# A change to a kernel

A Trainium2 kernel in raw Bass. Each change is traced through the code before it is run; then its result is given, and at the end why.

## The inputs

From the reference program:

~~~python
kernel_name = 'mk_gnn_preln_d2_gnn_r32_ea6f09'
~~~

The reference program's inputs, by name, type and shape:

~~~text
x: float32 [128, 768]
src: int32 [2048]
dst: int32 [2048]
edge_attr_256: float32 [2048, 256]
L0_gnn_Wn: float32 [768, 768]
L0_gnn_bn: float32 [768]
L0_gnn_We: float32 [768, 256]
L0_gnn_be: float32 [768]
L0_gnn_W1: float32 [3, 768, 1536]
L0_gnn_b1: float32 [3, 768]
L0_gnn_ln_g: float32 [3, 768]
L0_gnn_ln_b: float32 [3, 768]
L0_gnn_W2: float32 [3, 768, 768]
L0_gnn_b2: float32 [3, 768]
L0_gnn_Wqkv: float32 [2304, 768]
L0_gnn_bqkv: float32 [2304]
L0_gnn_Wo: float32 [768, 768]
L0_gnn_bo: float32 [768]
L1_gnn_W: float32 [64, 64]
L1_gnn_attn_l: float32 [1, 12, 64]
L1_gnn_attn_r: float32 [1, 12, 64]
L1_gnn_W_res: float32 [64, 64]
~~~

## The kernel

This version passes the check below. Parts that the changes do not touch are left out, as marked.

~~~python
from contextlib import ExitStack
import concourse.bass as bass
from concourse import mybir
ALU = mybir.AluOpType
# ... lines 5 to 10 stand in the diff
D = 768
DE = 256
E = 2048
L = 3
C = D // 128
HC = C // 2
HF = D // 2
ET = E // 128
NH0, DH0 = 8, 96
NH1, DH1 = 12, 64
QG = HF // DH0
ZG = 4
NG = NH1 // ZG
EPS = 1e-5
# ... lines 25 to 40 stand in the diff
            return ctx.enter_context(nc.sbuf_tensor(name, shape, dt))
        def sem(name):
            return ctx.enter_context(nc.semaphore(name))
        banks = [ctx.enter_context(nc.psum_tensor(f"bank{i}", [128, 512], F32)) for i in range(8)]
        ring = sb("ring", [128, SLOTS, GU, HF])
        we_sb = sb("we_sb", [128, DE // 128, D])
        wo_slot = GROUPS % SLOTS
        wo_slots = -(-NH0 * D // (GU * HF))
# ... lines 49 to 55 stand in the diff
            for s in shape[1:]:
                size *= s
            words = size if dt == F32 else (size + 1) // 2
            flat = shared[0:shape[0], taken[when]:taken[when] + words]
            taken[when] += words
            if dt != F32:
                flat = flat.bitcast(dt)[:, 0:size]
            if len(shape) == 3:
                return flat.rearrange("p (a b) -> p a b", a=shape[1])
            if len(shape) == 4:
# ... lines 66 to 97 stand in the diff
        rstd = sb("rstd", [128, 1])
# ... lines 99 to 106 stand in the diff
        kT = sb("kT", [DH0, 2, QG, 128])
        top = sb("top", [128, 2, QG])
        ntop = sb("ntop", [128, 2, QG])
        probs = share("late", [128, 2, QG, 128])
# ... lines 111 to 119 stand in the diff
        vlr = sb("vlr", [128, C * 2 * NH1])
        a_parts = sb("a_parts", [96, 128], BF16)
        a_mid = sb("a_mid", [2 * NH1, 128], BF16)
# ... lines 123 to 145 stand in the diff
        bias_split = sem("bias_split")
        ef_psum, count_psum, vlr_psum = sem("ef_psum"), sem("count_psum"), sem("vlr_psum")
        ef_ready, count_ready, vlr_ready = sem("ef_ready"), sem("count_ready"), sem("vlr_ready")
        wbd_zero = sem("wbd_zero")
        edge_psum, edge_ready = sem("edge_psum"), sem("edge_ready")
# ... lines 151 to 158 stand in the diff
        score_psum, top_ready, exp_ready = sem("score_psum"), sem("top_ready"), sem("exp_ready")
        probs_ready, probsT_psum, probsT_ready = sem("probs_ready"), sem("probsT_psum"), sem("probsT_ready")
        attn_psum, attn_ready = sem("attn_psum"), sem("attn_ready")
        o_psum = sem("o_psum")
        a_psum, a_ready = sem("a_psum"), sem("a_ready")
        ft_psum, ft_ready, res_ready = sem("ft_psum"), sem("ft_ready"), sem("res_ready")
# ... lines 165 to 196 stand in the diff
                cs = slice(g * ZG * DH1, (g + 1) * ZG * DH1)
                sp.dma_start(out[:, cs], y[:, cs]).then_inc(stored, 16)
            sp.wait_ge(stored, 16 * NG)
        @block.gpsimd
        def _(pool):
# ... lines 202 to 222 stand in the diff
                    pool.wait_ge(pool_c, n)
                    nc.gpsimd.affine_select(out=t[:], in_=t[:], compare_op=ALU.not_equal, fill=1.0,
                                            base=-32 * part - off, pattern=[[-1, NH1], [0, 128]],
                                            channel_multiplier=1).then_inc(pool_c, 1)
# ... lines 227 to 256 stand in the diff
            def xhat_turn(n):
                for c in range(C):
                    if c % HC == 0:
                        pe.wait_ge(xhat_ready, 2 * n + c // HC + 1)
                    mm = pe.transpose(banks[4 + c // HC][:, c % HC * 128:(c % HC + 1) * 128],
                                      xhat[:, c * 128:(c + 1) * 128], ident[:])
                    if c % HC == HC - 1:
                        mm.then_inc(xhatT_psum, 1)
            def nodes_turn(ver, half):
                pe.wait_ge(nodes_ready, 2 * ver + half + 1)
                for c in range(half * HC, (half + 1) * HC):
# ... lines 268 to 349 stand in the diff
                    pe.wait_ge(qkT_ready, i - 1)
                for h in range(QG):
                    mm = pe.transpose(banks[4 + i % 2][0:DH0, h * 128:(h + 1) * 128],
# ... lines 353 to 366 left out
            def attend(g):
# ... lines 368 to 372 left out
                mm.then_inc(attn_psum, 1)
            def project_out(half, g):
# ... lines 375 to 407 stand in the diff
                pe.wait_ge(hT_ready, C * (1 + L) + c + 1)
                mm = pe.matmul(banks[0][0:2 * NH1, 0:128], vlr[:, c * 2 * NH1:(c + 1) * 2 * NH1], hT[:, c, :],
                               start=c == 0, stop=c == C - 1)
            mm.then_inc(a_psum, 1)
# ... lines 412 to 414 left out
            for c in range(C):
                o = banks[1 + c // 2][:, c % 2 * 256:c % 2 * 256 + 256]
# ... lines 417 to 423 stand in the diff
                bank = banks[zb[g]]
                hs = slice(g * ZG, (g + 1) * ZG)
# ... lines 426 to 428 left out
                for h in range(ZG):
                    mm = pe.matmul(bank[:, h * 128:(h + 1) * 128], sel_l[:, g * ZG + h, :], a_parts[:],
# ... lines 431 to 461 stand in the diff
                    rs = slice(half * DH1, (half + 1) * DH1)
                    act.dma_start(wbd[rs, t, rs], gat_wt[t]).then_inc(in_wbd, 16)
# ... lines 464 to 466 left out
            def turned_relu(n, l=None):
                for c in range(C):
                    if c % HC == 0:
                        act.wait_ge(xhatT_psum, 2 * n + c // HC + 1)
                    src = banks[4 + c // HC][:, c % HC * 128:(c % HC + 1) * 128]
# ... lines 472 to 502 stand in the diff
            def exps(g):
                act.wait_ge(top_ready, g + 1)
                for h in range(QG):
                    ins = nc.scalar.activation(probs[:, g, h, :], banks[6 + g][:, h * 128:(h + 1) * 128], ACT.Exp,
                                               bias=ntop[:, g, h:h + 1], scale=SCALE,
                                               accum_out=psum_[:, g, h:h + 1])
                ins.then_inc(exp_ready, 1)
# ... lines 510 to 522 stand in the diff
            for b in range(NG):
                act.wait_ge(ft_psum, b + 1)
                src = banks[1 + b][:].rearrange("p (c t h o) -> p c t h o", c=2, t=2, h=2)
# ... lines 526 to 534 left out
        def _(dve):
            links = [0]
            def link(ins):
                links[0] += 1
                ins.then_inc(vchain, 1)
# ... lines 540 to 551 stand in the diff
                V.bn_aggr(mv[:], stats[:].rearrange("p a b -> p (a b)")).then_inc(stats_ready, 1)
            def normalise(n, halves):
                dve.wait_ge(std_ready, n + 1)
                link(V.reciprocal(rstd[:], std[:]))
# ... lines 556 to 582 stand in the diff
            for half in range(2):
                rs = slice(half * DH1, (half + 1) * DH1)
                for t in range(2):
# ... lines 586 to 614 stand in the diff
            def qkT_out(i):
                dve.wait_ge(qkT_psum, i + 1)
                V.tensor_copy((qT if i % 2 == 0 else kT)[:, i // 2, :, :],
                              banks[4 + i % 2][0:DH0, :].rearrange("p (h n) -> p h n", h=QG)).then_inc(qkT_ready, 1)
# ... lines 619 to 622 left out
            def divide(g):
                dve.wait_ge(exp_ready, g + 1)
                link(V.reciprocal(prec[:, g, :], psum_[:, g, :]))
                V.tensor_tensor(probs[:, g, :, :], probs[:, g, :, :],
                                prec[:, g, :].unsqueeze(2).to_broadcast([128, QG, 128]), ALU.mult).then_inc(probs_ready, 1)
            def attn_out(g):
# ... lines 629 to 640 stand in the diff
            attn_out(1)
# ... lines 642 to 646 left out
            aggregate_stats()
# ... lines 648 to 654 stand in the diff
            V.tensor_copy(a_parts[32:32 + R, :], a_rest[:])
            link(V.tensor_copy(a_mid[:], a_rest[:]))
            V.tensor_tensor(a_parts[64:64 + R, :], a_rest[:], a_mid[:], ALU.subtract).then_inc(a_ready, 1)
# ... lines 658 to 693 left out
def kernel(**inputs):
    import numpy as np
# ... lines 696 to 710 stand in the diff
        "idx": np.stack([a["src"].reshape(128, ET), a["dst"].reshape(128, ET)], 1),
        "ef": a["edge_attr_256"].reshape(128, ET, DE),
# ... lines 713 to 721 stand in the diff
    }
# ... lines 723 to 729 left out
~~~

## The check

Each version is built for the chip and then run in the instruction-level simulator with its race detector on. The run must end, and the outputs must be finite and agree with the reference within bounds. A version can fail by a data race, a semaphore race, a deadlock, NaN or inf, wrong values, a read of memory that it has not written, or a refusal by the build. The simulator fills memory that was never written with NaN and refuses most reads of bytes that still belong to an earlier tile.

## Change 1, to the kernel above

~~~diff
--- before.py
+++ after.py
@@ -5,6 +5,7 @@
 ACT = mybir.ActivationFunctionType
 AX = mybir.AxisListType
 F32 = mybir.dt.float32
+F32R = mybir.dt.float32r
 BF16 = mybir.dt.bfloat16
 I32 = mybir.dt.int32
 N = 128
@@ -25,16 +26,23 @@
 SCALE = DH0 ** -0.5
 SLOPE = 0.2
 MASKED = -1e30
-GU = 6
+JU = 3
+GU = 2 * JU
 SLOTS = 8
-U_N = 2 * C
-U_1 = 4 * C
-U_L = U_1 + U_N
-GROUPS = (U_N + L * U_L + 6 * C) // GU
-BIAS = {"n": 0, "1": D, "2": D + L * D, "qkv": D + 2 * L * D, "o": 4 * D + 2 * L * D}
+JSLOTS = 4
+G_N = 2
+G_1, G_2 = 4, 2
+G_L = G_1 + G_2
+G_QKV = 6
+GROUPS = G_N + L * G_L + G_QKV
+J_L = 2 * G_1
+JOBS = [(G_N + l * G_L + i // 2, i % 2) for l in range(L) for i in range(J_L)]
+JOBS += [(GROUPS - G_QKV + i // 2, i % 2) for i in range(2 * G_QKV)]
+BIAS = {"n": (0, 0), "1": (0, D), "2": (32, 0), "o": (32, L * D), "qkv": (64, 0)}
+BW = (L + 1) * D
 BT = 5 * D + 2 * L * D
 BR = BT // 128
-def build(nc, x, idx, ef, wstream, we, wo, biases, be, ln_cols, gat_w, gat_wt, gat_attn, out):
+def build(nc, x, idx, ef, wstream, we, wo, biases, cols_in, gat_w, gat_wt, gat_attn, out):
     ctx = ExitStack()
     with ctx:
         def sb(name, shape, dt=F32):
@@ -49,7 +57,7 @@
         assert wo_slot + wo_slots <= SLOTS
         wo_sb = ring[0:DH0].rearrange("p s u f -> p (s u f)")[
             :, wo_slot * GU * HF:wo_slot * GU * HF + NH0 * D].rearrange("p (h f) -> p h f", h=NH0)
-        shared = sb("shared", [128, ET * DE + ET * 128 + ET * 64 + (ET * 129 + 1) // 2])
+        shared = sb("shared", [128, ET * DE + ET * 128 + ET * 64 + ET * 64])
         taken = {"early": 0, "late": 0}
         def share(when, shape, dt=F32):
             size = 1
@@ -66,32 +74,38 @@
                 return flat.rearrange("p (a b c) -> p a b c", a=shape[1], b=shape[2])
             return flat
         ef_sb = share("early", [128, ET, DE])
+        late_at = [(wo_slot + wo_slots) * GU * HF]
+        def late(shape):
+            size = shape[1] * (shape[2] if len(shape) == 3 else 1)
+            flat = ring[0:shape[0]].rearrange("p s u f -> p (s u f)")[:, late_at[0]:late_at[0] + size]
+            late_at[0] += size
+            assert late_at[0] <= SLOTS * GU * HF
+            return flat if len(shape) == 2 else flat.rearrange("p (a b) -> p a b", a=shape[1])
+        w_hi = sb("w_hi", [128, JSLOTS, JU, HF], F32R)
+        w_lo = sb("w_lo", [128, JSLOTS, JU, HF], F32R)
         x_sb = sb("x_sb", [128, D])
         idx_sb = sb("idx_sb", [128, 2, ET], I32)
         idxf = sb("idxf", [128, 2, ET])
-        iota = sb("iota", [128, 128])
+        iota = sb("iota", [128, 128], BF16)
         ident = sb("ident", [128, 128])
         identb = sb("identb", [128, 128], BF16)
-        ones3 = sb("ones3", [3, 128], BF16)
-        onesc = sb("onesc", [128, 1], BF16)
+        ones = sb("ones", [128, 128], BF16)
         eps = sb("eps", [128, 1])
         oh_dst = share("early", [128, ET, 128])
         oh_dstb = share("early", [128, ET, 128], BF16)
-        oh_srcb = share("early", [128, ET, 129], BF16)
+        oh_srcb = share("early", [128, ET, 128], BF16)
         ef_sumT = sb("ef_sumT", [128, DE // 128, 128])
         countT = sb("countT", [128, 128])
-        degree = sb("degree", [128, 1])
+        degree = sb("degree", [128, 128])
         diag = sb("diag", [128, 128])
         mixT = sb("mixT", [128, 128])
         mask = sb("mask", [128, 128], BF16)
-        degree_row = sb("degree_row", [1, 128])
-        be_sb = sb("be_sb", [1, D])
         edgeT = sb("edgeT", [128, C, 128])
-        cols = sb("cols", [128, 2, L * C])
+        cols = sb("cols", [128, 2 * L + 1, C])
         bias_sb = sb("bias_sb", [BR, 128])
         bias_p = sb("bias_p", [BR, 3, 128], BF16)
         bias_r = sb("bias_r", [BR, 2, 128])
-        brow = sb("brow", [3, BT], BF16)
+        brow = sb("brow", [64 + 3, BW], BF16)
         stats = sb("stats", [128, 2, 6])
         mv = sb("mv", [128, 2])
         std = sb("std", [128, 1])
@@ -99,8 +113,11 @@
         xhat = sb("xhat", [128, D])
         hT = sb("hT", [128, C, 128])
         nodes = sb("nodes", [128, D])
-        nodesT = sb("nodesT", [128, C, 128])
-        aggT = sb("aggT", [128, C, 128])
+        nodesT_hi = sb("nodesT_hi", [128, C, 128], F32R)
+        nodesT_lo = sb("nodesT_lo", [128, C, 128], F32R)
+        agg = xhat[:].rearrange("p (c n) -> p c n", c=C)
+        aggT_hi = sb("aggT_hi", [128, C, 128], F32R)
+        aggT_lo = sb("aggT_lo", [128, C, 128], F32R)
         qk = share("late", [128, 4, HF])
         v = share("late", [128, 2, HF])
         qT = sb("qT", [DH0, 2, QG, 128])
@@ -111,9 +128,9 @@
         psum_ = sb("psum_", [128, 2, QG])
         prec = sb("prec", [128, 2, QG])
         probsT = share("late", [128, 2, QG, 128])
-        attnT = sb("attnT", [DH0, NH0, 128])
+        attnT = late([DH0, NH0, 128])
         xn = sb("xn", [128, D])
-        x1 = sb("x1", [128, D])
+        x1 = late([128, D])
         w2x = sb("w2x", [DH1, 128])
         attn_lr = sb("attn_lr", [DH1, 2 * NH1])
         wbd = sb("wbd", [128, 2, 128])
@@ -123,23 +140,24 @@
         a_rest = sb("a_rest", [2 * NH1, 128])
         sel_l = sb("sel_l", [96, NH1, 128], BF16)
         sel_r = sb("sel_r", [96, NH1, 128], BF16)
-        ft = sb("ft", [128, NH1, DH1 + 1])
-        res = sb("res", [128, NH1, DH1])
+        ft = late([128, NH1, DH1 + 1])
+        res = late([128, NH1, DH1])
         zl = share("late", [128, NH1, 128])
         nzm = sb("nzm", [128, NH1])
         w = share("late", [128, NH1, 128])
-        wT = sb("wT", [128, NH1, 128])
+        wT = late([128, NH1, 128])
         den = sb("den", [128, NH1])
         rden = sb("rden", [128, NH1])
-        agg1 = sb("agg1", [128, NH1, DH1])
-        y = sb("y", [128, D])
+        agg1 = late([128, NH1, DH1])
+        y = late([128, D])
         in_x, in_idx, in_we, in_wo, in_small, in_bias, in_brow, in_gat, in_wbd = map(
             sem, ["in_x", "in_idx", "in_we", "in_wo", "in_small", "in_bias", "in_brow", "in_gat", "in_wbd"])
         in_ef = [sem(f"in_ef{i}") for i in range(4)]
         in_slot = [sem(f"in_slot{i}") for i in range(SLOTS)]
-        own_used = sem("own_used")
+        hi_ready, lo_ready, job_used = sem("hi_ready"), sem("lo_ready"), sem("job_used")
         pool_c = sem("pool_c")
         consts = sem("consts")
+        ft_ones = sem("ft_ones")
         sels = sem("sels")
         vchain, achain = sem("vchain"), sem("achain")
         onehot_f, onehot_b = sem("onehot_f"), sem("onehot_b")
@@ -151,8 +169,9 @@
         stats_ready, std_ready, xhat_ready = sem("stats_ready"), sem("std_ready"), sem("xhat_ready")
         xhatT_psum, hT_ready = sem("xhatT_psum"), sem("hT_ready")
         nodes_psum, nodes_ready = sem("nodes_psum"), sem("nodes_ready")
-        nodesT_psum, nodesT_ready = sem("nodesT_psum"), sem("nodesT_ready")
+        nodesT_psum, nodesT_hi_ready, nodesT_lo_ready = sem("nodesT_psum"), sem("nodesT_hi_ready"), sem("nodesT_lo_ready")
         agg_psum, agg_ready = sem("agg_psum"), sem("agg_ready")
+        agg_hi_ready, agg_lo_ready = sem("agg_hi_ready"), sem("agg_lo_ready")
         h1_psum = sem("h1_psum")
         qkv_psum, qkv_ready = sem("qkv_psum"), sem("qkv_ready")
         qkT_psum, qkT_ready = sem("qkT_psum"), sem("qkT_ready")
@@ -165,32 +184,33 @@
         z_psum, zl_ready, nzm_ready, w_ready = sem("z_psum"), sem("zl_ready"), sem("nzm_ready"), sem("w_ready")
         wT_psum, wT_ready = sem("wT_psum"), sem("wT_ready")
         gagg_psum, y_ready, stored = sem("gagg_psum"), sem("y_ready"), sem("stored")
-        def unit(u):
-            return ring[:, u // GU % SLOTS, u % GU, :]
-        assert GU == C
+        def unit(g, i):
+            return ring[:, g % SLOTS, i, :]
         last_use = [(nodes_psum, 1), (nodes_psum, 2)]
         for l in range(L):
-            for half in range(2):
-                last_use += [(own_used, 2 * l + half + 1), (h1_psum, 2 * l + half + 1)]
+            last_use += [(lo_ready, J_L * l + 2 * i + 2) for i in range(G_1)]
             last_use += [(nodes_psum, 2 * l + 3), (nodes_psum, 2 * l + 4)]
-        last_use += [(qkv_psum, i + 1) for i in range(6)]
+        last_use += [(lo_ready, J_L * L + 2 * i + 2) for i in range(G_QKV)]
         def bank3(b, n):
             return banks[b][:, 0:n * 128].rearrange("p (c n) -> p c n", c=n)
         block = ctx.enter_context(nc.Block())
         @block.sync
         def _(sp):
-            sp.dma_start(idx_sb[:], idx).then_inc(in_idx, 16)
-            for i in range(4):
-                sp.dma_start(ef_sb[:, 4 * i:4 * i + 4, :], ef[:, 4 * i:4 * i + 4, :]).then_inc(in_ef[i], 16)
-                if i == 0:
-                    sp.dma_start(x_sb[:], x).then_inc(in_x, 16)
-            for g in range(GROUPS):
+            def load(g):
                 if g >= SLOTS:
                     sp.wait_ge(*last_use[g - SLOTS])
                 sp.dma_start(ring[:, g % SLOTS, :, :], wstream[g]).then_inc(in_slot[g % SLOTS], 16)
-                if g == U_N // GU - 1:
-                    sp.dma_start(we_sb[:], we).then_inc(in_we, 16)
-            sp.wait_ge(*last_use[GROUPS - SLOTS + wo_slots - 1])
+            sp.dma_start(idx_sb[:], idx).then_inc(in_idx, 16)
+            sp.dma_start(x_sb[:], x).then_inc(in_x, 16)
+            for g in range(G_N + 2):
+                load(g)
+            for i in range(4):
+                sp.dma_start(ef_sb[:, 4 * i:4 * i + 4, :], ef[:, 4 * i:4 * i + 4, :]).then_inc(in_ef[i], 16)
+            sp.dma_start(we_sb[:], we).then_inc(in_we, 16)
+            for g in range(G_N + 2, GROUPS):
+                load(g)
+            for i in range(wo_slots):
+                sp.wait_ge(*last_use[GROUPS - SLOTS + i])
             sp.dma_start(wo_sb[:], wo).then_inc(in_wo, 16)
             for g in range(NG):
                 sp.wait_ge(y_ready, g + 1)
@@ -202,21 +222,18 @@
             nc.gpsimd.iota(iota[:], [[1, 128]], base=0, channel_multiplier=0,
                            allow_small_or_imprecise_dtypes=True).then_inc(consts, 1)
             nc.gpsimd.memset(ident[:], 0.0).then_inc(pool_c, 1)
-            nc.gpsimd.memset(oh_srcb[:, :, 128:129], 1.0).then_inc(consts, 1)
-            nc.gpsimd.memset(ones3[:], 1.0).then_inc(consts, 1)
-            nc.gpsimd.memset(onesc[:], 1.0).then_inc(consts, 1)
+            nc.gpsimd.memset(ones[:], 1.0).then_inc(consts, 1)
             nc.gpsimd.memset(eps[:], EPS).then_inc(consts, 1)
             pool.wait_ge(pool_c, 1)
             nc.gpsimd.affine_select(out=ident[:], in_=ident[:], compare_op=ALU.not_equal, fill=1.0, base=0,
                                     pattern=[[-1, 128]], channel_multiplier=1).then_inc(consts, 1)
             nc.gpsimd.memset(wbd[:], 0.0).then_inc(wbd_zero, 1)
             nc.gpsimd.memset(vlr[:], 0.0).then_inc(wbd_zero, 1)
-            pool.wait_ge(consts, 6)
+            pool.wait_ge(consts, 4)
             nc.gpsimd.tensor_copy(identb[:], ident[:]).then_inc(sels, 1)
             nc.gpsimd.memset(sel_l[:], 0.0).then_inc(pool_c, 1)
             nc.gpsimd.memset(sel_r[:], 0.0).then_inc(pool_c, 1)
             nc.gpsimd.memset(a_parts[:], 0.0).then_inc(sels, 1)
-            nc.gpsimd.memset(ft[:, :, DH1:DH1 + 1], 1.0).then_inc(sels, 1)
             n = 3
             for part in range(3):
                 for t, off in ((sel_l, 0), (sel_r, NH1)):
@@ -227,30 +244,43 @@
                     n += 1
             pool.wait_ge(pool_c, n)
             nc.gpsimd.memset(den[:], 0.0).then_inc(sels, 1)
+            pool.wait_ge(bias_split, 3)
+            for p in range(3):
+                r = 0
+                for q, rows in ((0, (L + 1) * C), (32, (L + 1) * C), (64, L * C)):
+                    pool.dma_start(brow[q + p:q + p + 1, 0:rows * 128].rearrange("o (r n) -> o r n", n=128),
+                                  bias_p[r:r + rows, p, :]).then_inc(in_brow, 16)
+                    r += rows
+            pool.wait_ge(lo_ready, len(JOBS))
+            nc.gpsimd.memset(ft[:, :, DH1:DH1 + 1], 1.0).then_inc(ft_ones, 1)
         @block.tensor
         def _(pe):
-            def weights(u):
-                if u % GU == 0:
-                    g = u // GU
-                    pe.wait_ge(in_slot[g % SLOTS], 16 * (g // SLOTS + 1))
-            def bias(bank, at, stop=False):
-                pe.matmul(bank[:, 0:HF], ones3[:], brow[:, at:at + HF], start=True, stop=stop)
-            pe.wait_ge(consts, 6)
-            for j in range(ET):
-                if j % 4 == 0:
-                    pe.wait_ge(onehot_f, j // 4 + 1)
-                    pe.wait_ge(in_ef[j // 4], 16)
-                for k in range(2):
-                    mm = pe.matmul(banks[k][:, 0:128], ef_sb[:, j, k * 128:(k + 1) * 128], oh_dst[:, j, :],
-                                   start=j == 0, stop=j == ET - 1)
-            mm.then_inc(ef_psum, 1)
+            def landed(g):
+                pe.wait_ge(in_slot[g % SLOTS], 16 * (g // SLOTS + 1))
+            def bias(bank, name, at, stop=False):
+                p, c = BIAS[name]
+                return pe.matmul(bank[:, 0:HF], ones[p:p + 3, :], brow[p:p + 3, c + at:c + at + HF],
+                                 start=False, stop=stop)
+            def products(bank, j, his, los, start, act_lo):
+                js = j % JSLOTS
+                pe.wait_ge(hi_ready, j + 1)
+                for i in range(JU):
+                    pe.matmul(bank[:, 0:HF], his[i], w_hi[:, js, i, :], start=start and i == 0, stop=False)
+                pe.wait_ge(lo_ready, j + 1)
+                for i in range(JU):
+                    pe.matmul(bank[:, 0:HF], his[i], w_lo[:, js, i, :], start=False, stop=False)
+                pe.wait_ge(*act_lo)
+                for i in range(JU):
+                    mm = pe.matmul(bank[:, 0:HF], los[i], w_hi[:, js, i, :], start=False, stop=False)
+                mm.then_inc(job_used, 1)
+            pe.wait_ge(consts, 4)
             pe.wait_ge(onehot_b, 2)
             for j in range(ET):
-                pe.matmul(banks[6][:, 0:128], oh_srcb[:, j, 0:128], oh_dstb[:, j, :], start=j == 0, stop=j == ET - 1)
+                pe.matmul(banks[6][:, 0:128], oh_srcb[:, j, :], oh_dstb[:, j, :], start=j == 0, stop=j == ET - 1)
             for j in range(ET):
-                pe.matmul(banks[7][:, 0:129], oh_dstb[:, j, :], oh_srcb[:, j, :], start=j == 0, stop=j == ET - 1)
+                pe.matmul(banks[7][:, 0:128], oh_dstb[:, j, :], oh_srcb[:, j, :], start=j == 0, stop=j == ET - 1)
             for j in range(ET):
-                mm = pe.matmul(banks[2][0:1, 0:128], onesc[:], oh_dstb[:, j, :], start=j == 0, stop=j == ET - 1)
+                mm = pe.matmul(banks[2][:, 0:128], ones[:], oh_dstb[:, j, :], start=j == 0, stop=j == ET - 1)
             mm.then_inc(count_psum, 1)
             pe.wait_ge(in_gat, 48)
             pe.matmul(banks[3][:, 0:2 * NH1], w2x[:], attn_lr[:], start=True, stop=True).then_inc(vlr_psum, 1)
@@ -268,82 +298,87 @@
                     mm = pe.transpose(banks[4 + half][:, c % HC * 128:(c % HC + 1) * 128],
                                       nodes[:, c * 128:(c + 1) * 128], ident[:])
                 mm.then_inc(nodesT_psum, 1)
-            def nodes_product(ver, u0, at):
+            def nodes_product(ver, g0, name, at):
                 for half in range(2):
                     if ver == 0:
                         pe.wait_ge(count_ready, 4)
                         pe.wait_ge(vlr_ready, 4)
                     bank = banks[2 + half]
-                    bias(bank, at + half * HF)
+                    landed(g0 + half)
                     for k in range(C):
-                        u = u0 + half * C + k
-                        weights(u)
                         pe.wait_ge(hT_ready, C * ver + k + 1)
                         if half == 1 and k == HC:
                             nodes_turn(ver, 0)
-                        mm = pe.matmul(bank[:, 0:HF], hT[:, k, :], unit(u), start=False, stop=k == C - 1)
+                        if k == C - 1:
+                            pe.wait_ge(in_brow, 144)
+                            bias(bank, name, at + half * HF)
+                        mm = pe.matmul(bank[:, 0:HF], hT[:, k, :], unit(g0 + half, k), start=k == 0, stop=k == C - 1)
                     mm.then_inc(nodes_psum, 1)
+            def nodes_job(bank, ver, j, part, start=False):
+                ks = range(part * HC, (part + 1) * HC)
+                pe.wait_ge(nodesT_hi_ready, 2 * ver + part + 1)
+                products(bank, j, [nodesT_hi[:, k, :] for k in ks], [nodesT_lo[:, k, :] for k in ks], start,
+                         (nodesT_lo_ready, 2 * ver + part + 1))
+            def aggregate(l, half):
+                pe.wait_ge(agg_ready, 2 * l)
+                for c in range(half * HC, (half + 1) * HC):
+                    mm = pe.matmul(banks[6 + half][:, c % HC * 128:(c % HC + 1) * 128],
+                                   nodes[:, c * 128:(c + 1) * 128], mixT[:], start=True, stop=True)
+                mm.then_inc(agg_psum, 1)
+            def agg_job(bank, l, j, part):
+                ks = range(part * HC, (part + 1) * HC)
+                pe.wait_ge(agg_hi_ready, 2 * l + part + 1)
+                products(bank, j, [aggT_hi[:, k, :] for k in ks], [aggT_lo[:, k, :] for k in ks], False,
+                         (agg_lo_ready, 2 * l + part + 1))
             xhat_turn(0)
-            pe.wait_ge(in_brow, 48)
-            nodes_product(0, 0, BIAS["n"])
-            pe.wait_ge(in_we, 16)
-            pe.wait_ge(in_small, 32)
-            pe.wait_ge(ef_ready, 1)
-            for c in range(C):
-                o = banks[6 + c // HC][:, c % HC * 128:(c % HC + 1) * 128]
-                cs = slice(c * 128, (c + 1) * 128)
-                pe.matmul(o, we_sb[:, 0, cs], ef_sumT[:, 0, :], start=True, stop=False)
-                pe.matmul(o, we_sb[:, 1, cs], ef_sumT[:, 1, :], start=False, stop=False)
-                mm = pe.matmul(o, be_sb[:, cs], degree_row[:], start=False, stop=True)
-            mm.then_inc(edge_psum, 1)
+            nodes_product(0, 0, "n", 0)
             for l in range(L):
-                u0 = U_N + l * U_L
-                def aggregate(half):
-                    if l == 0:
-                        pe.wait_ge(edge_ready, 1)
-                    else:
-                        pe.wait_ge(agg_ready, 2 * l)
-                    for c in range(half * HC, (half + 1) * HC):
-                        mm = pe.matmul(banks[6 + half][:, c % HC * 128:(c % HC + 1) * 128],
-                                       nodes[:, c * 128:(c + 1) * 128], mixT[:], start=True, stop=True)
-                    mm.then_inc(agg_psum, 1)
-                aggregate(0)
+                j0 = J_L * l
+                h0, h1 = banks[0], banks[1]
+                nodes_job(h0, l, j0, 0, start=True)
+                nodes_turn(l, 1)
+                if l > 0:
+                    aggregate(l, 0)
+                    aggregate(l, 1)
+                nodes_job(h1, l, j0 + 1, 0, start=True)
+                nodes_job(h0, l, j0 + 2, 1)
+                nodes_job(h1, l, j0 + 3, 1)
+                if l == 0:
+                    pe.wait_ge(onehot_f, 1)
+                    for j in range(ET):
+                        if j % 4 == 0:
+                            pe.wait_ge(in_ef[j // 4], 16)
+                        for k in range(2):
+                            mm = pe.matmul(banks[2 + k][:, 0:128], ef_sb[:, j, k * 128:(k + 1) * 128],
+                                           oh_dst[:, j, :], start=j == 0, stop=j == ET - 1)
+                    mm.then_inc(ef_psum, 1)
+                    pe.wait_ge(in_we, 16)
+                    pe.wait_ge(ef_ready, 1)
+                    for c in range(C):
+                        o = banks[6 + c // HC][:, c % HC * 128:(c % HC + 1) * 128]
+                        cs = slice(c * 128, (c + 1) * 128)
+                        pe.matmul(o, we_sb[:, 0, cs], ef_sumT[:, 0, :], start=True, stop=False)
+                        mm = pe.matmul(o, we_sb[:, 1, cs], ef_sumT[:, 1, :], start=False, stop=True)
+                    mm.then_inc(edge_psum, 1)
+                    pe.wait_ge(edge_ready, 1)
+                    aggregate(l, 0)
+                    aggregate(l, 1)
                 for half in range(2):
                     bank = banks[half]
-                    bias(bank, BIAS["1"] + l * D + half * HF)
-                    for k in range(2 * C):
-                        u = u0 + half * 2 * C + k
-                        weights(u)
-                        if half == 0 and k == 0:
-                            pe.wait_ge(nodesT_ready, 2 * l + 1)
-                        if half == 0 and k == HC:
-                            nodes_turn(l, 1)
-                            aggregate(1)
-                            pe.wait_ge(nodesT_ready, 2 * l + 2)
-                        if half == 0 and k == C:
-                            pe.wait_ge(agg_ready, 2 * l + 2)
-                        lhs = nodesT[:, k, :] if k < C else aggT[:, k - C, :]
-                        mm = pe.matmul(bank[:, 0:HF], lhs, unit(u), start=False, stop=k == 2 * C - 1)
-                        if k == C - 1:
-                            mm.then_inc(own_used, 1)
-                    mm.then_inc(h1_psum, 1)
+                    agg_job(bank, l, j0 + 4 + 2 * half, 0)
+                    agg_job(bank, l, j0 + 5 + 2 * half, 1)
+                    bias(bank, "1", l * D + half * HF, stop=True).then_inc(h1_psum, 1)
                 xhat_turn(1 + l)
-                nodes_product(1 + l, u0 + U_1, BIAS["2"] + l * D)
-            u0 = U_N + L * U_L
-            def project(i, bank, at):
-                if i >= 4:
+                nodes_product(1 + l, G_N + l * G_L + G_1, "2", l * D)
+            j0 = J_L * L
+            qkv_banks = [banks[i] for i in (0, 1, 2, 3, 0, 1)]
+            def project(i, part, job):
+                if i >= 4 and part == 0:
                     pe.wait_ge(qkv_ready, i - 3)
-                bias(bank, BIAS["qkv"] + at)
-                for k in range(C):
-                    u = u0 + i * C + k
-                    weights(u)
-                    if i == 0 and k == 0:
-                        pe.wait_ge(nodesT_ready, 2 * L + 1)
-                    if i == 0 and k == HC:
-                        nodes_turn(L, 1)
-                        pe.wait_ge(nodesT_ready, 2 * L + 2)
-                    mm = pe.matmul(bank[:, 0:HF], nodesT[:, k, :], unit(u), start=False, stop=k == C - 1)
-                mm.then_inc(qkv_psum, 1)
+                nodes_job(qkv_banks[i], L, j0 + job, part, start=part == 0)
+                if part == 1:
+                    at = [0, D, HF, D + HF, 2 * D, 2 * D + HF][i]
+                    bias(qkv_banks[i], "qkv", at, stop=True).then_inc(qkv_psum, 1)
             def turn_qk(i):
                 pe.wait_ge(qkv_ready, i + 1)
                 if i >= 2:
@@ -375,33 +410,41 @@
                 bank = banks[6 + half]
                 if g == 0:
                     pe.wait_ge(exp_ready, half + 1)
-                    bias(bank, BIAS["o"] + half * HF)
                 pe.wait_ge(attn_ready, g + 1)
                 for h in range(g * QG, (g + 1) * QG):
                     mm = pe.matmul(bank[:, 0:HF], attnT[:, h, :], wo_sb[:, h, half * HF:(half + 1) * HF],
-                                   start=False, stop=h == NH0 - 1)
+                                   start=h == 0, stop=h == NH0 - 1)
+                    if h == 0:
+                        bias(bank, "o", half * HF)
                 if g == 1:
                     mm.then_inc(o_psum, 1)
-            project(0, banks[0], 0)
-            project(1, banks[1], D)
+            project(0, 0, 0)
+            nodes_turn(L, 1)
+            project(1, 0, 1)
+            project(0, 1, 2)
+            project(1, 1, 3)
+            project(2, 0, 4)
             turn_qk(0)
-            project(2, banks[2], HF)
             turn_qk(1)
-            project(3, banks[3], D + HF)
+            project(2, 1, 5)
             scores(0)
+            project(3, 0, 6)
+            project(3, 1, 7)
+            project(4, 0, 8)
             turn_qk(2)
-            project(4, banks[0], 2 * D)
             turn_qk(3)
+            project(4, 1, 9)
             scores(1)
-            project(5, banks[1], 2 * D + HF)
             turn_probs(0)
+            project(5, 0, 10)
+            project(5, 1, 11)
             attend(0)
             pe.wait_ge(in_wo, 16)
             project_out(0, 0)
+            project_out(1, 0)
             turn_probs(1)
             attend(1)
             project_out(0, 1)
-            project_out(1, 0)
             project_out(1, 1)
             xhat_turn(1 + L)
             for c in range(C):
@@ -417,7 +460,7 @@
                 mm = pe.matmul(o, hT[:, c, :], wbd[:], start=True, stop=True)
                 if c % 2 == 1:
                     mm.then_inc(ft_psum, 1)
-            pe.wait_ge(sels, 4)
+            pe.wait_ge(sels, 3)
             pe.wait_ge(a_ready, 1)
             zb = [6, 7, 0]
             for g in range(NG):
@@ -431,31 +474,34 @@
                                    start=False, stop=h == ZG - 1)
                 mm.then_inc(z_psum, 1)
             tb = [4, 5, 6]
-            for g in range(NG):
+            def turn_weights(g):
                 pe.wait_ge(w_ready, ZG * (g + 1))
                 for h in range(ZG):
                     mm = pe.transpose(banks[tb[g]][:, h * 128:(h + 1) * 128], w[:, g * ZG + h, :], ident[:])
                 mm.then_inc(wT_psum, 1)
+            def gather(g):
                 pe.wait_ge(wT_ready, g + 1)
                 pe.wait_ge(ft_ready, NG)
+                pe.wait_ge(ft_ones, 1)
                 pe.wait_ge(res_ready, NG)
                 for h in range(ZG):
                     hh = g * ZG + h
                     mm = pe.matmul(banks[1 + g][:, h * (DH1 + 1):(h + 1) * (DH1 + 1)], wT[:, hh, :], ft[:, hh, :],
                                    start=True, stop=True)
                 mm.then_inc(gagg_psum, 1)
+            turn_weights(0)
+            turn_weights(1)
+            gather(0)
+            turn_weights(2)
+            gather(1)
+            gather(2)
         @block.scalar
         def _(act):
             act.dma_start(bias_sb[:], biases).then_inc(in_bias, 16)
-            act.dma_start(cols[:], ln_cols).then_inc(in_small, 16)
-            act.dma_start(be_sb[:], be).then_inc(in_small, 16)
+            act.dma_start(cols[:], cols_in).then_inc(in_small, 16)
             act.dma_start(w2x[:, 0:DH1], gat_w).then_inc(in_gat, 16)
             act.dma_start(w2x[:, DH1:128], gat_w).then_inc(in_gat, 16)
             act.dma_start(attn_lr[:], gat_attn).then_inc(in_gat, 16)
-            act.wait_ge(bias_split, 3)
-            for p in range(3):
-                act.dma_start(brow[p:p + 1, :].rearrange("o (r n) -> o r n", n=128),
-                              bias_p[:, p, :]).then_inc(in_brow, 16)
             act.wait_ge(wbd_zero, 1)
             for half in range(2):
                 for t in range(2):
@@ -472,31 +518,53 @@
                     if l is None:
                         nc.scalar.activation(hT[:, c, :], src, ACT.Relu).then_inc(hT_ready, 1)
                     else:
-                        i = l * C + c
-                        nc.scalar.activation(hT[:, c, :], src, ACT.Relu, scale=cols[:, 0, i:i + 1],
-                                             bias=cols[:, 1, i:i + 1]).then_inc(hT_ready, 1)
-            def nodesT_out(ver, half):
+                        nc.scalar.activation(hT[:, c, :], src, ACT.Relu, scale=cols[:, l, c:c + 1],
+                                             bias=cols[:, L + l, c:c + 1]).then_inc(hT_ready, 1)
+            def nodesT_high(ver, half):
                 act.wait_ge(nodesT_psum, 2 * ver + half + 1)
-                nc.scalar.copy(nodesT[:, half * HC:(half + 1) * HC, :], bank3(4 + half, HC)).then_inc(nodesT_ready, 1)
-            act.wait_ge(consts, 6)
+                nc.scalar.copy(nodesT_hi[:, half * HC:(half + 1) * HC, :],
+                               bank3(4 + half, HC)).then_inc(nodesT_hi_ready, 1)
+            def agg_high(l, half):
+                act.wait_ge(agg_ready, 2 * l + half + 1)
+                cs = slice(half * HC, (half + 1) * HC)
+                nc.scalar.copy(aggT_hi[:, cs, :], agg[:, cs, :]).then_inc(agg_hi_ready, 1)
+            def high(j):
+                g, part = JOBS[j]
+                act.wait_ge(in_slot[g % SLOTS], 16 * (g // SLOTS + 1))
+                if j >= JSLOTS:
+                    act.wait_ge(job_used, j - JSLOTS + 1)
+                nc.scalar.copy(w_hi[:, j % JSLOTS, :, :],
+                               ring[:, g % SLOTS, part * JU:(part + 1) * JU, :]).then_inc(hi_ready, 1)
+            act.wait_ge(consts, 4)
             std_of(0)
             turned_relu(0)
+            act.wait_ge(onehot_b, 2)
+            nc.scalar.copy(oh_dst[:], oh_dstb[:]).then_inc(onehot_f, 1)
+            nodesT_high(0, 0)
+            high(0)
+            nodesT_high(0, 1)
+            for j in (1, 2, 3, 4, 5):
+                high(j)
             act.wait_ge(ef_psum, 1)
             for k in range(2):
-                ins = nc.scalar.copy(ef_sumT[:, k, :], banks[k][:, 0:128])
+                ins = nc.scalar.copy(ef_sumT[:, k, :], banks[2 + k][:, 0:128])
             ins.then_inc(ef_ready, 1)
-            nodesT_out(0, 0)
-            act.wait_ge(edge_psum, 1)
-            for half in range(2):
-                ins = nc.scalar.copy(edgeT[:, half * HC:(half + 1) * HC, :], bank3(6 + half, HC))
-            ins.then_inc(edge_ready, 1)
-            act.wait_ge(in_small, 32)
+            act.wait_ge(in_small, 16)
             for l in range(L):
-                nodesT_out(l, 1)
+                j0 = J_L * l
+                if l > 0:
+                    nodesT_high(l, 1)
+                    high(j0 + 4)
+                agg_high(l, 0)
+                agg_high(l, 1)
+                for j in range(j0 + 5 + (l == 0), j0 + 10):
+                    high(j)
                 std_of(1 + l)
                 turned_relu(1 + l, l)
-                nodesT_out(1 + l, 0)
-            nodesT_out(L, 1)
+                high(j0 + 10)
+                nodesT_high(1 + l, 0)
+                high(j0 + 11)
+            nodesT_high(L, 1)
             def qkv_out(i, dst):
                 act.wait_ge(qkv_psum, i + 1)
                 nc.scalar.copy(dst, banks[[0, 1, 2, 3, 0, 1][i]][:, 0:HF]).then_inc(qkv_ready, 1)
@@ -510,13 +578,24 @@
             def probsT_out(g):
                 act.wait_ge(probsT_psum, g + 1)
                 nc.scalar.copy(probsT[:, g, :, :], bank3(4 + g, QG)).then_inc(probsT_ready, 1)
-            for i in range(4):
-                qkv_out(i, qk[:, i, :])
+            j0 = J_L * L
+            high(j0 + 4)
+            high(j0 + 5)
+            qkv_out(0, qk[:, 0, :])
+            qkv_out(1, qk[:, 1, :])
+            high(j0 + 6)
+            high(j0 + 7)
+            qkv_out(2, qk[:, 2, :])
+            high(j0 + 8)
             exps(0)
+            high(j0 + 9)
+            qkv_out(3, qk[:, 3, :])
+            high(j0 + 10)
             qkv_out(4, v[:, 0, :])
+            high(j0 + 11)
+            probsT_out(0)
             exps(1)
             qkv_out(5, v[:, 1, :])
-            probsT_out(0)
             probsT_out(1)
             std_of(1 + L)
             turned_relu(1 + L)
@@ -540,12 +619,10 @@
                 dve.wait_ge(vchain, links[0])
             V = nc.vector
             dve.wait_ge(in_idx, 16)
-            dve.wait_ge(consts, 6)
+            dve.wait_ge(consts, 4)
             link(V.tensor_copy(idxf[:], idx_sb[:]))
             for j in range(ET):
-                ins = V.tensor_scalar(oh_dst[:, j, :], iota[:], idxf[:, 1, j:j + 1], None, ALU.is_equal)
-                if j % 4 == 3:
-                    ins.then_inc(onehot_f, 1)
+                V.tensor_scalar(oh_srcb[:, j, :], iota[:], idxf[:, 0, j:j + 1], None, ALU.is_equal)
             def stats_half(half, src):
                 return V.bn_stats(stats[:, half, :], src)
             def aggregate_stats():
@@ -556,27 +633,25 @@
                 for half in range(2):
                     V.tensor_scalar(xhat[:, half * HF:(half + 1) * HF], halves[half], mv[:, 0:1], rstd[:, 0:1],
                                     ALU.subtract, ALU.mult).then_inc(xhat_ready, 1)
+            dve.wait_ge(in_x, 16)
+            link(stats_half(0, x_sb[:, 0:HF]))
+            link(stats_half(1, x_sb[:, HF:D]))
+            aggregate_stats()
+            for j in range(ET):
+                ins = V.tensor_scalar(oh_dstb[:, j, :], iota[:], idxf[:, 1, j:j + 1], None, ALU.is_equal)
+            ins.then_inc(onehot_b, 2)
+            normalise(0, [x_sb[:, 0:HF], x_sb[:, HF:D]])
             dve.wait_ge(in_bias, 16)
             link(V.tensor_copy(bias_p[:, 0, :], bias_sb[:]))
             link(V.tensor_tensor(bias_r[:, 0, :], bias_sb[:], bias_p[:, 0, :], ALU.subtract))
             link(V.tensor_copy(bias_p[:, 1, :], bias_r[:, 0, :]))
             V.tensor_tensor(bias_p[:, 2, :], bias_r[:, 0, :], bias_p[:, 1, :], ALU.subtract).then_inc(bias_split, 3)
-            dve.wait_ge(in_x, 16)
-            link(stats_half(0, x_sb[:, 0:HF]))
-            link(stats_half(1, x_sb[:, HF:D]))
-            aggregate_stats()
-            for j in range(ET):
-                V.tensor_scalar(oh_srcb[:, j, 0:128], iota[:], idxf[:, 0, j:j + 1], None, ALU.is_equal)
-            normalise(0, [x_sb[:, 0:HF], x_sb[:, HF:D]])
-            V.tensor_copy(oh_dstb[:, 0:8, :], oh_dst[:, 0:8, :]).then_inc(onehot_b, 1)
-            V.tensor_copy(oh_dstb[:, 8:16, :], oh_dst[:, 8:16, :]).then_inc(onehot_b, 1)
             dve.wait_ge(count_psum, 1)
             V.tensor_copy(countT[:], banks[6][:, 0:128]).then_inc(count_ready, 1)
-            link(V.tensor_copy(degree[:], banks[7][:, 128:129]))
+            V.tensor_copy(degree[:], banks[2][:, 0:128]).then_inc(count_ready, 1)
             V.tensor_scalar(mask[:], banks[7][:, 0:128], 0.0, MASKED, ALU.is_equal, ALU.mult).then_inc(count_ready, 1)
-            V.tensor_copy(degree_row[:], banks[2][0:1, 0:128]).then_inc(count_ready, 1)
-            link(V.tensor_scalar(diag[:], ident[:], degree[:, 0:1], None, ALU.mult))
-            dve.wait_ge(count_ready, 1)
+            dve.wait_ge(count_ready, 2)
+            link(V.tensor_tensor(diag[:], ident[:], degree[:], ALU.mult))
             V.tensor_tensor(mixT[:], diag[:], countT[:], ALU.add).then_inc(count_ready, 1)
             dve.wait_ge(vlr_psum, 1)
             dve.wait_ge(wbd_zero, 2)
@@ -586,29 +661,74 @@
                     o = half + NH1 * t
                     V.tensor_copy(vlr[rs, o:o + (C - 1) * 26 + 1:26],
                                   banks[3][rs, o:o + 11:2]).then_inc(vlr_ready, 1)
-            def nodes_out(ver):
-                for half in range(2):
-                    hs = slice(half * HF, (half + 1) * HF)
-                    dve.wait_ge(nodes_psum, 2 * ver + half + 1)
-                    if ver == 0:
-                        V.tensor_copy(nodes[:, hs], banks[2 + half][:, 0:HF]).then_inc(nodes_ready, 1)
-                    else:
-                        V.tensor_tensor(nodes[:, hs], banks[2 + half][:, 0:HF], nodes[:, hs],
-                                        ALU.add).then_inc(nodes_ready, 1)
-            nodes_out(0)
+            def nodes_out(ver, half):
+                hs = slice(half * HF, (half + 1) * HF)
+                dve.wait_ge(nodes_psum, 2 * ver + half + 1)
+                if ver == 0:
+                    V.tensor_copy(nodes[:, hs], banks[2 + half][:, 0:HF]).then_inc(nodes_ready, 1)
+                else:
+                    V.tensor_tensor(nodes[:, hs], banks[2 + half][:, 0:HF], nodes[:, hs],
+                                    ALU.add).then_inc(nodes_ready, 1)
+            def nodesT_low(ver, half):
+                dve.wait_ge(nodesT_hi_ready, 2 * ver + half + 1)
+                cs = slice(half * HC, (half + 1) * HC)
+                V.tensor_tensor(nodesT_lo[:, cs, :], bank3(4 + half, HC), nodesT_hi[:, cs, :].bitcast(F32),
+                                ALU.subtract).then_inc(nodesT_lo_ready, 1)
+            def agg_sum(l, half):
+                dve.wait_ge(agg_psum, 2 * l + half + 1)
+                cs = slice(half * HC, (half + 1) * HC)
+                V.tensor_tensor(agg[:, cs, :], bank3(6 + half, HC), edgeT[:, cs, :], ALU.add).then_inc(agg_ready, 1)
+            def agg_low(l, half):
+                dve.wait_ge(agg_hi_ready, 2 * l + half + 1)
+                cs = slice(half * HC, (half + 1) * HC)
+                V.tensor_tensor(aggT_lo[:, cs, :], agg[:, cs, :], aggT_hi[:, cs, :].bitcast(F32),
+                                ALU.subtract).then_inc(agg_lo_ready, 1)
+            def low(j):
+                g, part = JOBS[j]
+                dve.wait_ge(hi_ready, j + 1)
+                V.tensor_tensor(w_lo[:, j % JSLOTS, :, :], ring[:, g % SLOTS, part * JU:(part + 1) * JU, :],
+                                w_hi[:, j % JSLOTS, :, :].bitcast(F32), ALU.subtract).then_inc(lo_ready, 1)
+            nodes_out(0, 0)
+            nodesT_low(0, 0)
+            nodes_out(0, 1)
+            low(0)
+            nodesT_low(0, 1)
+            for j in (1, 2, 3, 4, 5):
+                low(j)
+            dve.wait_ge(edge_psum, 1)
+            dve.wait_ge(in_small, 16)
+            for c in range(C):
+                ins = V.scalar_tensor_tensor(out=edgeT[:, c, :], in0=degree[:], scalar=cols[:, 2 * L, c:c + 1],
+                                             in1=banks[6 + c // HC][:, c % HC * 128:(c % HC + 1) * 128],
+                                             op0=ALU.mult, op1=ALU.add)
+            ins.then_inc(edge_ready, 1)
             dve.wait_ge(edge_ready, 1)
             for l in range(L):
-                for half in range(2):
-                    dve.wait_ge(agg_psum, 2 * l + half + 1)
-                    cs = slice(half * HC, (half + 1) * HC)
-                    V.tensor_tensor(aggT[:, cs, :], bank3(6 + half, HC), edgeT[:, cs, :],
-                                    ALU.add).then_inc(agg_ready, 1)
-                for half in range(2):
-                    dve.wait_ge(h1_psum, 2 * l + half + 1)
-                    link(stats_half(half, banks[half][:, 0:HF]))
+                j0 = J_L * l
+                if l > 0:
+                    nodesT_low(l, 1)
+                agg_sum(l, 0)
+                agg_sum(l, 1)
+                agg_low(l, 0)
+                agg_low(l, 1)
+                for j in range(j0 + 4 + 2 * (l == 0), j0 + 8):
+                    low(j)
+                dve.wait_ge(h1_psum, 2 * l + 1)
+                link(stats_half(0, banks[0][:, 0:HF]))
+                low(j0 + 8)
+                dve.wait_ge(h1_psum, 2 * l + 2)
+                link(stats_half(1, banks[1][:, 0:HF]))
                 aggregate_stats()
                 normalise(1 + l, [banks[0][:, 0:HF], banks[1][:, 0:HF]])
-                nodes_out(1 + l)
+                low(j0 + 9)
+                low(j0 + 10)
+                nodes_out(1 + l, 0)
+                nodesT_low(1 + l, 0)
+                low(j0 + 11)
+                nodes_out(1 + l, 1)
+            nodesT_low(L, 1)
+            j0 = J_L * L
+            low(j0 + 4)
             dve.wait_ge(nodes_ready, 2 * (L + 1))
             V.tensor_tensor(xn[:], nodes[:], x_sb[:], ALU.add).then_inc(vchain, 1)
             links[0] += 1
@@ -629,12 +749,19 @@
                 dve.wait_ge(attn_psum, g + 1)
                 V.tensor_copy(attnT[:, g * QG:(g + 1) * QG, :],
                               banks[2 + g][0:DH0, :].rearrange("p (h n) -> p h n", h=QG)).then_inc(attn_ready, 1)
+            low(j0 + 5)
             qkT_out(0)
             qkT_out(1)
+            low(j0 + 6)
+            low(j0 + 7)
             tops(0)
+            low(j0 + 8)
+            low(j0 + 9)
+            divide(0)
             qkT_out(2)
-            divide(0)
             qkT_out(3)
+            low(j0 + 10)
+            low(j0 + 11)
             tops(1)
             divide(1)
             attn_out(0)
@@ -648,7 +775,7 @@
             normalise(1 + L, [x1[:, 0:HF], x1[:, HF:D]])
             R = 2 * NH1
             dve.wait_ge(a_psum, 1)
-            dve.wait_ge(sels, 4)
+            dve.wait_ge(sels, 3)
             a_bank = banks[0][0:R, 0:128]
             link(V.tensor_copy(a_parts[0:R, :], a_bank))
             link(V.tensor_tensor(a_rest[:], a_bank, a_parts[0:R, :], ALU.subtract))
@@ -696,15 +823,18 @@
     import concourse.bacc as bacc
     from concourse.bass_utils import run_bass_kernel_spmd as run
     a = {k: np.asarray(v) for k, v in inputs.items()}
-    def units(wt):
-        i, o = wt.shape
-        return wt.reshape(i // 128, 128, o // HF, HF).transpose(2, 0, 1, 3).reshape(-1, 128, HF)
+    def units(w):
+        o, i = w.shape
+        return w.T.reshape(i // 128, 128, o // HF, HF).transpose(2, 0, 1, 3)
     pre = "L0_gnn_"
-    stream = [units(a[pre + "Wn"].T)]
+    flat = lambda u: u.reshape(-1, 128, HF)
+    stream = [flat(units(a[pre + "Wn"]))]
     for l in range(L):
-        stream += [units(a[pre + "W1"][l].T), units(a[pre + "W2"][l].T)]
-    wqkv = units(a[pre + "Wqkv"].T).reshape(6, C, 128, HF)
-    stream += [wqkv[[0, 2, 1, 3, 4, 5]].reshape(-1, 128, HF)]
+        u = units(a[pre + "W1"][l])
+        stream += [u[0, 0:HC], u[1, 0:HC], u[0, HC:C], u[1, HC:C], u[0, C:], u[1, C:]]
+        stream += [flat(units(a[pre + "W2"][l]))]
+    q0, q1, k0, k1, v0, v1 = units(a[pre + "Wqkv"])
+    stream += [q0[0:HC], k0[0:HC], q0[HC:C], k0[HC:C], q1, k1, v0, v1]
     stream = np.concatenate(stream)
     arrays = {
         "x": a["x"],
@@ -713,9 +843,8 @@
         "wstream": stream.reshape(GROUPS, GU, 128, HF).transpose(0, 2, 1, 3),
         "we": a[pre + "We"].T.reshape(DE // 128, 128, D).transpose(1, 0, 2),
         "wo": a[pre + "Wo"].T.reshape(NH0, DH0, D).transpose(1, 0, 2),
-        "biases": np.concatenate([a[pre + n].reshape(-1) for n in ("bn", "b1", "b2", "bqkv", "bo")]).reshape(BR, 128),
-        "be": a[pre + "be"].reshape(1, D),
-        "ln_cols": np.stack([a[pre + n].reshape(L * C, 128).T for n in ("ln_g", "ln_b")], 1),
+        "biases": np.concatenate([a[pre + n].reshape(-1) for n in ("bn", "b1", "b2", "bo", "bqkv")]).reshape(BR, 128),
+        "cols_in": np.concatenate([a[pre + n].reshape(-1, C, 128) for n in ("ln_g", "ln_b", "be")]).transpose(2, 0, 1),
         "gat_w": a["L1_gnn_W"],
         "gat_wt": np.stack([a["L1_gnn_W"].T, a["L1_gnn_W_res"].T]),
         "gat_attn": np.concatenate([a["L1_gnn_attn_l"][0].T, a["L1_gnn_attn_r"][0].T], 1),
~~~

### Trace

1. The diff, in order.
   - Constants: F32R, JU=3, JSLOTS=4, group and job tables, BIAS as (partition, column).
   - `build` loses `be` and `ln_cols` and gains `cols_in`; `shared` shrinks.
   - `late()` places attnT, x1, ft, res, wT, agg1 and y in `ring`; w_hi/w_lo are new.
   - iota becomes bf16, `ones` replaces ones3/onesc, degree is [128,128], brow has 67 partitions.
   - nodesT/aggT become hi/lo pairs; `agg` aliases xhat.
   - Semaphores hi_ready, lo_ready, job_used, ft_ones and the agg/nodesT hi/lo ones are added; own_used goes.
   - Sync load order changes; brow DMAs move to Pool; consts becomes 4, sels 3.
   - PE: `products`, jobs, edge work moved into l=0, QKV order, project_out, gather order.
   - ACT and DVE: `high`/`low` interleaved. Host: stream order, biases, cols_in.

2. Space. GROUPS = 2+18+6 = 26, so wo_slot = 2, and wo needs ceil(6144/2304) = 3 slots. `late_at` starts at 11520. The late buffers are 1024+768+780+768+1536+768+768 = 6412, ending at 17932 of 18432. `shared` early is 4096+2048+1024+1024 = 8192 words, exact; late is 1536+768+768+768+1536+1536 = 6912.

3. Does SBUF fit? Bytes per partition:
   - ring 73728, we 6144, shared 32768, w_hi/w_lo 36864: 149504.
   - x_sb, idx pair, iota, ident, identb, ones, eps: 154116.
   - ef_sumT, four 512-byte tiles, mask, edgeT, cols 168: 160684.
   - bias tiles 2304, brow 6144, stats group 64: 169196.
   - xhat/hT/nodes 9216, four hi/lo tiles 12288: 190700.
   - qT/kT 8192, four small 128, xn 3072: 202092.
   - w2x 512, attn_lr 96, wbd 1024, vlr 576, a_* 1024: 205324.
   - sel 6144, nzm/den/rden 144: 211612.
   The Trainium skill's SBUF page gives about 208 KiB usable, 212992. About 1,200 bytes remain, enough for modest padding.

4. Ring reuse. Groups 21, 22, 23 lie in slots 5, 6, 7 under the late buffers. attnT is written after attn_psum; `attend(0)` follows `project(5, 1, 11)`, which waits lo_ready 36. Every `low` waits hi_ready, so both readers have finished. The ft memset has `pool.wait_ge(lo_ready, len(JOBS))`, with 24+12 = 36. The wo load waits last_use[18..20] = nodes_psum 7, 8 and lo_ready 26, the true last readers of slots 2, 3, 4.

5. Host order. W1 gives u0[0:3],u1[0:3] | u0[3:6],u1[3:6] | u0[6:] | u1[6:]. Jobs 0..3 serve h0,h1,h0,h1, and agg jobs j0+4+2*half, j0+5+2*half match. QKV: q0,k0 interleaved, then q1,k1,v0,v1, against `at` = 0, D, HF, D+HF, 2D, 2D+HF. Biases: rows 24, 24, 18 sum to BR = 66; "o" sits at (32, 3D) after b2. cols_in is [7,6,128] transposed to [128,7,6], so column 2L is be.

6. Could w_hi or w_lo be overwritten under PE? `high(j)` waits job_used j-3, which the last product of job j-4 raises; PE consumes jobs in ascending order. `low(j)` waits hi_ready j+1, inheriting the same fact. Job 4: job_used 1. Job 35: job_used 32. TensorE matmuls complete in program order per the skill's TensorE page, so the slot is free.

7. Deadlock at l=0. PE job 0 needs nodesT_hi 1, hi 1, lo 1, nodesT_lo 1. ACT does nodesT_high(0,0), high(0) before waiting for nodesT_psum 2. DVE does nodesT_low(0,0), nodes_out(0,1), low(0). PE then turns half 1 and runs jobs 1..3; high(5) needs job_used 2. Then ef matmuls need onehot_f, issued by ACT earlier; ef_ready, edge_psum, edge_ready and the aggregates follow without a return edge. DVE low(6) comes after agg_low, high(6) after agg_high, both available.

8. Middle trip, l=1 (j0=8). lo_ready 9 comes from low(j0+8) of l=0, between the two stats halves; its high(8) needs job_used 5, raised in half 0. low(10) waits high(10), after turned_relu(1), which needs xhat already normalised by DVE. nodes_out(1,0) then frees nodes_turn(1,0); nodesT_high(1,0), high(11), low(11) follow. high(12) needs job_used 9, and job 8 runs before nodes_turn(1,1). Loads 12 and 13 wait lo_ready 6 and 8; group 14 waits nodes_psum 3. No cycle.

9. Last stretch, j0=24. high(28), high(29) need job_used 25, 26. qkv_out(2) waits job 29, whose low(29) precedes qkT_out. high(33) follows exps(0), which needs tops(0), behind low(30) and low(31) on DVE; jobs 30..32 need lo 31..33, and low(33) waits high(33). qkv_out(4) needs job 33 with lo 34, present. high(35) needs job_used 32. low(35), tops(1), divide(1) then run; probsT_out(0) precedes exps(1), and turn_probs(0) needs divide(0). It drains.

10. PSUM. ef now uses banks 2 and 3: nodes_turn(0,1) waited nodes_ready 2, so they were evacuated; nodes_product(1) follows ef_ready. Banks 0/1 restart after xhat_ready; 6/7 after `pe.wait_ge(agg_ready, 2 * l)` or edge_ready. nodesT_low reads bank 4+half after ACT, ordered by nodesT_hi_ready. xhat_turn(1+l) follows nodesT_lo 2l+2. In project_out the h=0 product has `start=h == 0`, so bias accumulates; bank 6 has passed exp_ready 1, bank 7 exp_ready 2.

11. `agg` over xhat: agg_sum writes after agg_psum, beyond xhat_turn(l) on PE. normalise(1+l) comes after both agg_low calls, each of which waited agg_hi_ready, which covers ACT's reads; agg_low's own reads are covered by DVE's wait on h1_psum, since PE's products waited agg_lo_ready. aggT_hi is rewritten only after the next agg_psum. Both hazards are covered.

12. Legality and values. `ones[p:p+3]` at 0/32/64 are row-tile starts. Could a three-row bias overlap a neighbour in another row tile? Its neighbours use K=128 or K=96 from partition 0; tiles 0 and 32 are contained in those rows, and tile 64 follows full K=128 products. Both operands of each job product are F32R, rounded by the copy or subtract. Three products keep near-fp32 accuracy. degree over `ones` is the degree of node n in every row, right for diag and for `scalar_tensor_tensor`, which has one PSUM input. Small integers are exact in bf16.

13. Counts: consts iota, ones, eps, ident = 4; sels identb, a_parts, den = 3; in_brow 9×16 = 144, awaited whole; count_ready reaches 4 at mixT; in_small 16. Pool's wait on bias_split comes after everything earlier engines need from it.

14. `turn_weights(1)` now precedes gather(0). The loops producing w and wT are left out, so their order cannot be checked; printed waits ask only for w_ready 8 first.

15. No fault survives. The riskiest new access is the w_lo/w_hi rotation, closed by `act.wait_ge(job_used, j - JSLOTS + 1)`; next come the narrow SBUF margin and the unseen tail loops. The forecast is a pass.

Verdict before the run: it passes the check (chance of passing: 80 in 100).

### Result

The version passed the check.

## Why change 1 passed

A near version failed with a data race:

~~~text
RaceCondition: Single-core race (core 0)
WRITE(ring) without proper synchronization with prior op READ(ring) which is PE instruction #418, but this WRITE is only synchronized with PE instructions through #411. The current op is SDMA packets on HWDGE queue of SP (qSPDynamicHW) engines 0,1,2,3,4,5,6,7,8,9,10,11,12,13,14,15 (#33 on engine 0).
Prior Instruction I-767 :  PE Matmult wait:S[hT_ready]>=19 out=[dt.float32@bank2_set:[[512, 128], [1, 384]]] in=[dt.float32@ring_set+4608:[[18432, 128], [1, 384]], dt.float32@hT_set:[[768, 128], [1, 128]]] start_tensor_calc=True stop_tensor_calc=False tile_size=(128, 128) tile_position=(0, 0) 
[cut]
~~~

From that version to this one:

~~~diff
--- before.py
+++ after.py
@@ -210,5 +210,6 @@
             for g in range(G_N + 2, GROUPS):
                 load(g)
-            sp.wait_ge(*last_use[GROUPS - SLOTS + wo_slots - 1])
+            for i in range(wo_slots):
+                sp.wait_ge(*last_use[GROUPS - SLOTS + i])
             sp.dma_start(wo_sb[:], wo).then_inc(in_wo, 16)
             for g in range(NG):
~~~

The near version broke at the `wo` load, which overwrites ring slots 2, 3 and 4 (`wo_slot` = 26 % 8 = 2). Their last groups are 18, 19 and 20, whose `last_use` entries are `nodes_psum` 7, `nodes_psum` 8 and `lo_ready` 26. The loop `for i in range(wo_slots): sp.wait_ge(*last_use[GROUPS - SLOTS + i])` waits for all three.

The near version waited for entry 20 alone. In the old kernel that entry was `qkv_psum` 1, raised by PE after both `nodes_psum` marks, so one wait covered everything. Now it is raised on DVE by `low(25)`, which precedes `nodes_out(3, 0)` and says nothing of PE's W2 products. The message fits: the read waits `hT_ready` >= 19 (ver 3, k 0), writes bank2 and reads `ring_set+4608`, which is 2 × 2304, slot 2, group 18. PE was ordered only through #411, likely the bias product raising `h1_psum` 6; six transposes of `xhat_turn(3)` then lead to #418. The write is the `wo` load: group 18 is the last group loaded into slot 2, so no other SP write reaches those bytes after it.

The rule comes from the code and message: a write must be ordered after every reader of the bytes. The skill's DMA page adds that waits are made on the issuing sequencer before dispatch.

The trace in hindsight. The forecast was right. Step 4 decided it: it names `nodes_psum` 7, 8 and `lo_ready` 26 as the last readers of slots 2, 3, 4, and the near version's race, reported on slot 2, confirms that `lo_ready` 26 alone does not cover them.

Step 2 is false in "late is 1536+768+768+768+1536+1536 = 6912": `probs` and `probsT` are 2 × 4 × 128 = 1024 words each, so the sum is 7424, still below 8192.

Step 9 on `turn_probs(0)` rested on left-out lines. Step 14 left its order open because those loops are not printed; the pass settles that doubt and the narrow SBUF margin of step 3 for this build. Whether the row-tile ordering in step 12 holds on a chip is not run.

To carry over. When a release mark moves from one engine to another, recheck every single wait that stood for several earlier readers: a later entry in the list covers the earlier ones only if something orders their increments.
